# A change to a kernel

A Trainium2 kernel in Tile for eight cores. Each change is traced through the code before it is run; then its result is given, and at the end why.

## The inputs

From the reference program:

~~~python
kernel_name = 'mk_adj_resnorm_d1_adj_512_66fe6e'
~~~

The reference program's inputs, by name, type and shape, before any split over the cores:

~~~text
x: bfloat16 [128, 128, 512]
adj: bfloat16 [128, 128, 128]
L0_gnn_W1: bfloat16 [1024, 512]
L0_gnn_b1: bfloat16 [1024]
L0_gnn_gamma: bfloat16 [1024]
L0_gnn_beta: bfloat16 [1024]
L0_gnn_W2: bfloat16 [512, 1024]
L0_gnn_b2: bfloat16 [512]
~~~

## The kernel

This version passes the check below.

~~~python
import numpy as np
from concourse import bass, mybir
from concourse.libnrt import PhysicalAddress, get_dma_mask_from_physical, logical_to_physical_core_id
N_CORES = 8
G = 16
C = 128
D = 512
HID = 1024
HT = HID // 128
DK = D // 128
GROUPS = [2] * 7 + [1, 1]
SENDS = [(2 * k, 2, 0, 512) for k in range(3)] + [(g, 1, 0, 512) for g in range(6, 15)] + [
    (15, 1, 0, 256), (15, 1, 256, 256)]
N_DRAM = 3
EPS = 1e-5
FLT_MIN = 1.1754943508222875e-38
def input_shard_spec():
    m = ("core_a", "core_b", "hbm")
    return {
        "x": (m, None, None),
        "adj": (m, None, None),
        "L0_gnn_W2": (m, None),
    }
def kernel(tc, ins, outs):
    nc = tc.nc
    bf = mybir.dt.bfloat16
    f32 = mybir.dt.float32
    AF = mybir.ActivationFunctionType
    OP = mybir.AluOpType
    AX = mybir.AxisListType
    ET = mybir.EngineType
    x, adj = ins["x"], ins["adj"]
    w1, w2 = ins["L0_gnn_W1"], ins["L0_gnn_W2"]
    b1, b2 = ins["L0_gnn_b1"], ins["L0_gnn_b2"]
    gamma, beta = ins["L0_gnn_gamma"], ins["L0_gnn_beta"]
    out = outs[0]
    recv_dram = [nc.dram_tensor(f"recv_d{k}", (7, SENDS[k][1], C, D), bf) for k in range(N_DRAM)]
    from contextlib import ExitStack
    with ExitStack() as es:
        P = lambda name, bufs=1: es.enter_context(tc.sbuf_pool(name=name, bufs=bufs))
        const = P("const")
        recvp = P("recvp")
        ap_ = P("ap", 2)
        axp = P("axp", 2)
        rtp = P("rtp", 2)
        r2p = P("r2p", 2)
        xpp = P("xpp", 2)
        tp = P("tp", 3)
        zp = P("zp", 3)
        resp = P("resp", 3)
        smp = P("smp", 3)
        PS = lambda name, bufs: es.enter_context(tc.psum_pool(name=name, bufs=bufs))
        ps_u = PS("ps_u", 2)
        ps_z = PS("ps_z", 2)
        ps_y = PS("ps_y", 1)
        ps_p = PS("ps_p", 2)
        ps_s = PS("ps_s", 1)
        recv = [None] * N_DRAM + [
            recvp.tile([128, 7, SENDS[k][1], SENDS[k][3]], bf, name=f"recv{k}") for k in range(N_DRAM, len(SENDS))
        ]
        xt = const.tile([128, G, D], bf, name="xt")
        adjt = const.tile([128, 4, 512], bf, name="adjt")
        wb = const.tile([128, 4, 128], bf, name="wb")
        w1n = const.tile([128, 8, 512], bf, name="w1n")
        w1T = const.tile([128, 8, 4, 128], bf, name="w1T")
        w2n = const.tile([64, HID], bf, name="w2n")
        vecs = const.tile([24, 128], bf, name="vecs")
        vcol = const.tile([128, 24], f32, name="vcol")
        vcolb = const.tile([128, 24], bf, name="vcolb")
        b2n = const.tile([128, D], bf, name="b2n")
        b2h = const.tile([128, D], bf, name="b2h")
        gall = const.tile([128, 8, 576], bf, name="gall")
        ident = const.tile([128, 128], bf, name="ident")
        ident2 = const.tile([128, 128], bf, name="ident2")
        ones = const.tile([128, 128], bf, name="ones")
        ind = const.tile([128, 4], bf, name="ind")
        epst = const.tile([128, 1], f32, name="epst")
        AT = const.tile([128, G, 128], bf, name="AT")
        def load_adj(q):
            nc.sync.dma_start(out=adjt[:, q, :], in_=adj[4 * q:4 * q + 4].rearrange("g (p i) e -> (g p) (i e)", i=4))
        def load_wb(q0, q1):
            src = adj[:, 0, :].rearrange("(q g) e -> g q e", g=4)[:, q0:q1, :].unsqueeze(1).to_broadcast(
                [4, 32, q1 - q0, 128])
            nc.sync.dma_start(out=wb[:, q0:q1, :], in_=src)
        def load_w1(c):
            nc.sync.dma_start(out=w1n[:, 2 * c:2 * c + 2, :],
                              in_=w1[256 * c:256 * c + 256, :].rearrange("(t p) d -> p t d", p=128))
        def load_x(eng, g0, n):
            eng.dma_start(out=xt[:, g0:g0 + n, :], in_=x[g0:g0 + n].rearrange("g c d -> c g d"))
        es2 = ExitStack()
        es2.enter_context(tc.manual_schedule())
        load_adj(0)
        load_wb(0, 1)
        load_w1(0)
        load_x(nc.sync, 0, 2)
        load_w1(1)
        nc.sync.dma_start(out=w2n[:], in_=w2[:, :])
        load_w1(2)
        load_w1(3)
        load_x(nc.sync, 2, 2)
        load_adj(1)
        load_wb(1, 2)
        nc.sync.dma_start(out=b2n[:], in_=b2[:].unsqueeze(0).to_broadcast([128, D]))
        for q in (2, 3):
            load_adj(q)
            load_wb(q, q + 1)
        nc.vector.memset(ones[:], 1.0)
        nc.gpsimd.affine_select(
            out=ident[:], in_=ones[:], compare_op=OP.is_equal, fill=0.0, base=0,
            pattern=[[-1, 128]], channel_multiplier=1)
        nc.vector.memset(epst[:], EPS)
        for i, v in enumerate((b1, gamma, beta)):
            nc.gpsimd.dma_start(out=vecs[8 * i:8 * i + 8, :], in_=v[:].rearrange("(t p) -> t p", p=128))
        nc.gpsimd.affine_select(
            out=ident2[:], in_=ones[:], compare_op=OP.is_equal, fill=0.0, base=0,
            pattern=[[-1, 128]], channel_multiplier=1)
        nc.gpsimd.tensor_scalar(out=ident2[:], in0=ident2[:], scalar1=2.0, scalar2=None, op0=OP.mult)
        nc.vector.memset(ind[:], 0.0)
        for g in range(4):
            nc.vector.memset(ind[32 * g:32 * g + 32, g:g + 1], 1.0)
        warm = smp.tile([128, 1], f32, name="warm")
        nc.scalar.activation(warm[:], epst[:], AF.Sqrt)
        groups = [list(range(8))]
        shared = [gall[:]] + [r[:] for r in recv if r is not None] + [r[:] for r in recv_dram]
        n_steps = len(GROUPS)
        starts = [sum(GROUPS[:k]) for k in range(n_steps)]
        with tc.collective(replica_groups=groups, shared_outs=shared, sems=1 + len(SENDS)) as cc:
            def a_pre(q):
                H = ap_.tile([128, 4, 128], bf, name="H")
                a = adjt[:, q, :].rearrange("k (i e) -> k i e", i=4)
                nc.vector.tensor_scalar(out=H[:], in0=a, scalar1=0.0, scalar2=None, op0=OP.not_equal)
                prod = ap_.tile([128, 4, 128], bf, name="prod", bufs=1)
                dsum = smp.tile([128, 4], f32, name="dsum")
                for i in range(4):
                    nc.vector.scalar_tensor_tensor(out=prod[:, i, :], in0=a[:, i, :], scalar=0.0, in1=wb[:, q, :],
                                                   op0=OP.not_equal, op1=OP.mult, accum_out=dsum[:, i:i + 1])
                dn = smp.tile([128, 4], f32, name="dn")
                nc.vector.tensor_scalar(out=dn[:], in0=dsum[:], scalar1=FLT_MIN, scalar2=None, op0=OP.max)
                nc.vector.reciprocal(dn[:], dn[:])
                nc.vector.scalar_tensor_tensor(out=dn[:], in0=dsum[:], scalar=0.0, in1=dn[:],
                                               op0=OP.is_gt, op1=OP.mult)
                Hd = ap_.tile([128, 4, 128], bf, name="Hd")
                for i in range(4):
                    nc.vector.tensor_scalar(out=Hd[:, i, :], in0=H[:, i, :], scalar1=dn[:, i:i + 1], scalar2=None,
                                            op0=OP.mult)
                return H, Hd
            def a_t1(H):
                pdeg = ps_s.tile([128, 4], f32, name="sp")
                for i in range(4):
                    nc.tensor.matmul(pdeg[:], lhsT=H[:, i, :], rhs=ind[:], start=(i == 0), stop=(i == 3))
                bi = smp.tile([128, 4], f32, name="bi")
                nc.vector.tensor_scalar(out=bi[:], in0=pdeg[:], scalar1=1.0, scalar2=None, op0=OP.max)
                nc.vector.reciprocal(bi[:], bi[:])
                pT = ps_p.tile([128, 2, 4, 128], bf, name="pp")
                for i in range(4):
                    nc.tensor.transpose(pT[:, 0, i, :], H[:, i, :], ident[:])
                htb = ap_.tile([128, 512], bf, name="htb")
                nc.scalar.copy(htb[:].rearrange("e (k i) -> e i k", i=4), pT[:, 0])
                return pT, htb, bi
            def a_t2(Hd, pT, bi, halves=1):
                for i in range(4):
                    nc.tensor.transpose(pT[:, 1, i, :], Hd[:, i, :], ident[:])
                hts = ap_.tile([128, 512], bf, name="hts")
                w = 4 // halves
                for h in range(halves):
                    gsl = slice(h * w, h * w + w)
                    nc.vector.tensor_tensor(
                        out=hts[:].rearrange("e (g p i) -> e i g p", g=4, i=4)[:, :, gsl],
                        in0=pT[:, 1].rearrange("e i (g p) -> e i g p", g=4)[:, :, gsl],
                        in1=bi[:, gsl].unsqueeze(1).unsqueeze(3).to_broadcast([128, 4, w, 32]), op=OP.mult)
                return hts
            def a_s(q, htb, hts, g0=0, g1=4):
                pS = ps_p.tile([128, g1 - g0, 128], f32, name="pp")
                for g in range(g0, g1):
                    cs = slice(128 * g, 128 * g + 128)
                    nc.tensor.matmul(pS[:, g - g0, :], lhsT=htb[:, cs], rhs=hts[:, cs], start=True, stop=True)
                nc.scalar.copy(AT[:, 4 * q + g0:4 * q + g1, :], pS[:])
            def w1_chunk(c, pool, name, engs):
                pw = pool.tile([128, 2, 4, 128], bf, name=name)
                for t in range(2):
                    for dk in range(DK):
                        nc.tensor.transpose(pw[:, t, dk, :], w1n[:, 2 * c + t, dk * 128:(dk + 1) * 128], ident[:])
                if engs == "a":
                    nc.scalar.copy(w1T[:, 2 * c:2 * c + 2], pw[:])
                else:
                    nc.vector.tensor_copy(w1T[:, 2 * c:2 * c + 2], pw[:])
            def ax_mm(g):
                px = ps_p.tile([128, DK, 128], f32, name="pp")
                for dk in range(DK):
                    nc.tensor.matmul(px[:, dk, :], lhsT=xt[:, g, dk * 128:(dk + 1) * 128],
                                     rhs=AT[:, g, :], start=True, stop=True)
                return px
            def build_ax(g0, n, engs):
                ax = axp.tile([128, DK, n, 128], bf, name="ax")
                for j in range(n):
                    px = ax_mm(g0 + j)
                    if engs[j] == "a":
                        nc.scalar.copy(ax[:, :, j, :], px[:])
                    else:
                        nc.vector.tensor_copy(ax[:, :, j, :], px[:])
                return ax
            H, Hd = a_pre(0)
            pT, htb, bi = a_t1(H)
            w1_chunk(0, ps_u, "pu", "a")
            hts = a_t2(Hd, pT, bi, 2)
            pv = ps_s.tile([128, 24], f32, name="sp")
            nc.tensor.matmul(pv[:], lhsT=vecs[:], rhs=ident[:24, :24], start=True, stop=True)
            nc.vector.tensor_copy(vcol[:], pv[:])
            nc.vector.tensor_copy(vcolb[:], pv[:])
            pg = ps_y.tile([128, 8, 64], bf, name="py")
            for t in range(HT):
                nc.tensor.transpose(pg[:, t, :], w2n[:, t * 128:(t + 1) * 128], ident[:64, :64])
            w2T = const.tile([128, 8, 64], bf, name="w2T")
            nc.vector.tensor_copy(w2T[:], pg[:])
            a_s(0, htb, hts, 0, 2)
            wg = tp.tile([128, 8, 64], f32, name="tt")
            nc.gpsimd.tensor_tensor(out=wg[:], in0=w2T[:],
                                    in1=vcol[:, 8:16].unsqueeze(2).to_broadcast([128, 8, 64]), op=OP.mult)
            ax = build_ax(0, GROUPS[0], "va")
            w1_chunk(1, ps_u, "pu", "v")
            def w2_mid():
                pb = ps_s.tile([128, 2, 64], f32, name="sp")
                for m in range(2):
                    for t in range(HT):
                        nc.tensor.matmul(pb[:, m, :],
                                         lhsT=vcolb[:, 8 * (m + 1) + t:8 * (m + 1) + t + 1].to_broadcast([128, 128]),
                                         rhs=w2T[:, t, :], start=(t == 0), stop=(t == HT - 1))
                gs = const.tile([128, 576], bf, name="gs")
                mean = const.tile([128, 64], f32, name="mean")
                nc.vector.tensor_scalar(out=mean[:], in0=pb[:, 0, :], scalar1=1.0 / HID, scalar2=None, op0=OP.mult)
                nc.vector.tensor_tensor(out=gs[:, 0:512].rearrange("p (t o) -> p t o", t=8), in0=wg[:],
                                        in1=mean[:].unsqueeze(1).to_broadcast([128, 8, 64]), op=OP.subtract)
                nc.vector.tensor_copy(gs[:, 512:576], pb[:, 1, :])
                inc = cc.remote_dma_broadcast_einops(
                    gall[:], gs[:], remote_sem=cc.sems[0], repeat="R p f -> S p R f")
                for g in range(4, G, 4):
                    load_x(nc.gpsimd, g, 4)
                nc.gpsimd.tensor_scalar(out=b2h[:], in0=b2n[:], scalar1=0.5, scalar2=None, op0=OP.mult)
                return inc
            def layer1(k, n, ax, hooks, rT, alt=None, dve=()):
                for t in range(HT):
                    pool, nm = alt if alt and t % 2 else (ps_u, "pu")
                    pu = pool.tile([128, n * 128], f32, name=nm)
                    for dk in range(DK):
                        nc.tensor.matmul(pu[:], lhsT=w1T[:, t, dk, :],
                                         rhs=ax[:, dk].rearrange("p a b -> p (a b)"),
                                         start=(dk == 0), stop=(dk == DK - 1))
                    if t in dve:
                        nc.vector.tensor_scalar(out=rT[:, t, :], in0=pu[:], scalar1=vcol[:, t:t + 1], scalar2=0.0,
                                                op0=OP.add, op1=OP.max)
                    else:
                        nc.scalar.activation(rT[:, t, :], pu[:], AF.Relu, bias=vcol[:, t:t + 1], scale=1.0)
                    if t in hooks:
                        hooks[t]()
                return rT, r2
            def trees_pool(n, rT):
                sl = r2p.tile([128, 2, 2, n * 128], bf, name="sl")
                if n > 1:
                    s1 = r2p.tile([128, 4, n * 128], bf, name="s1")
                    nc.gpsimd.tensor_tensor(out=s1[:], in0=rT[:, 0:4, :], in1=rT[:, 4:8, :], op=OP.add)
                    nc.gpsimd.tensor_tensor(out=sl[:, 0], in0=s1[:, 0:2, :], in1=s1[:, 2:4, :], op=OP.add)
                return sl
            def squares(rT, r2, hs=(0, 1)):
                for h in hs:
                    nc.scalar.activation(r2[:, 4 * h:4 * h + 4, :], rT[:, 4 * h:4 * h + 4, :], AF.Square)
            def trees(n, r2, sl, eng=None):
                eng = eng or nc.vector
                l1 = r2p.tile([128, 4, n * 128], bf, name="l1")
                eng.tensor_tensor(out=l1[:], in0=r2[:, 0:4, :], in1=r2[:, 4:8, :], op=OP.add)
                eng.tensor_tensor(out=sl[:, 1], in0=l1[:, 0:2, :], in1=l1[:, 2:4, :], op=OP.add)
            class Stats:
                def __init__(self, k, apart=False):
                    self.n = n = GROUPS[k]
                    self.st = [None, ps_s.tile([128, n], f32, name="sp")] if apart else \
                        ps_s.tile([128, 2, n], f32, name="sp")
                    if apart:
                        self.st[0] = ps_y.tile([128, n], f32, name="py")
                    else:
                        self.st = [self.st[:, m, :] for m in range(2)]
                    self.rstd = smp.tile([128, n], f32, name="rstd")
                def mm(self, m, src, cnt):
                    for j in range(self.n):
                        for t in range(cnt):
                            nc.tensor.matmul(self.st[m][:, j:j + 1], lhsT=src[:, t, j * 128:(j + 1) * 128],
                                             rhs=ones[:, 0:1], start=(t == 0), stop=(t == cnt - 1))
                def sums(self):
                    ms = smp.tile([128, self.n], f32, name="ms")
                    nc.vector.tensor_scalar(out=ms[:], in0=self.st[0][:, :], scalar1=1.0 / 32, scalar2=None, op0=OP.mult)
                    self.msq = smp.tile([128, self.n], f32, name="msq")
                    nc.vector.tensor_tensor(out=self.msq[:], in0=ms[:], in1=ms[:], op=OP.mult)
                def squares(self):
                    self.var = smp.tile([128, self.n], f32, name="var")
                    for j in range(self.n):
                        nc.vector.tensor_scalar(out=self.var[:, j:j + 1], in0=self.st[1][:, j:j + 1],
                                                scalar1=self.msq[:, j:j + 1], scalar2=0.0,
                                                op0=OP.subtract, op1=OP.max)
                def root(self):
                    nc.scalar.activation(self.var[:], self.var[:], AF.Sqrt, bias=epst[:], scale=1.0 / HID)
                def recip(self):
                    nc.vector.reciprocal(self.rstd[:], self.var[:])
            def stats(k, sl):
                st = Stats(k)
                st.mm(0, sl[:, 0], 2)
                st.mm(1, sl[:, 1], 2)
                st.sums()
                st.squares()
                st.root()
                st.recip()
                return st.rstd
            def z_mm(pz, rT, j, hooks):
                cs = slice(j * 128, (j + 1) * 128)
                for t in range(HT):
                    nc.tensor.matmul(pz[:], lhsT=rT[:, t, cs], rhs=gall[:, :, t * 64:(t + 1) * 64],
                                     start=(t == 0), stop=(t == HT - 1))
                    if (j, t) in hooks:
                        hooks[(j, t)]()
            def z_out(p, pz, rstd, j):
                zs = zp.tile([128, 8, 64], bf, name="zs")
                nc.vector.scalar_tensor_tensor(
                    out=zs[:], in0=pz[:].rearrange("p (a b) -> p a b", b=64), scalar=rstd[:, j:j + 1],
                    in1=gall[:, :, 512:576], op0=OP.mult, op1=OP.add)
                p.zss.append(zs)
            def layer2a(k, rT, rstd, p, hooks):
                for j in range(GROUPS[k]):
                    pz = ps_z.tile([128, D], f32, name="pz")
                    z_mm(pz, rT, j, hooks)
                    z_out(p, pz, rstd, j)
            class LastGraph:
                h = 256
                def __init__(self, k, rT):
                    self.g, self.rT = starts[k], rT
                    self.pzs, self.pys = [], []
                def z(self, i, hooks):
                    self.pzs.append(ps_z.tile([128, self.h], f32, name="pz"))
                    for t in range(HT):
                        nc.tensor.matmul(self.pzs[i][:], lhsT=self.rT[:, t, :],
                                         rhs=gall[:, 4 * i:4 * i + 4, t * 64:(t + 1) * 64],
                                         start=(t == 0), stop=(t == HT - 1))
                        if t in hooks:
                            hooks[t]()
                def pre(self, i):
                    g, h = self.g, self.h
                    self.pys.append(ps_p.tile([128, h], f32, name="pp"))
                    cs = slice(i * h, i * h + h)
                    nc.tensor.matmul(self.pys[i][:], lhsT=AT[:, g, :], rhs=gall[:, 4 * i:4 * i + 4, 512:576],
                                     start=True, stop=False)
                    nc.tensor.matmul(self.pys[i][:], lhsT=ident2[:], rhs=xt[:, g, cs], start=False, stop=False)
                    nc.tensor.matmul(self.pys[i][:], lhsT=ones[0:1, :], rhs=b2n[0:1, cs], start=False, stop=False)
                def zs0(self, rstd):
                    self.zs = zp.tile([128, D], bf, name="zs")
                    nc.vector.tensor_scalar(out=self.zs[:, 0:self.h], in0=self.pzs[0][:], scalar1=rstd[:], scalar2=None,
                                            op0=OP.mult)
                def out(self, rstd):
                    h, pys, pzs, zs = self.h, self.pys, self.pzs, self.zs
                    nc.scalar.activation(zs[:, h:D], pzs[1][:], AF.Copy, scale=rstd[:])
                    bs = smp.tile([128, 2, 6], f32, name="bs2")
                    for i in range(2):
                        nc.tensor.matmul(pys[i][:], lhsT=AT[:, self.g, :], rhs=zs[:, i * h:i * h + h],
                                         start=False, stop=True)
                        nc.vector.bn_stats(out=bs[:, i, :], in_=pys[i][:])
                    mv = smp.tile([128, 2], f32, name="mvl")
                    nc.vector.bn_aggr(out=mv[:], in_=bs[:])
                    sd = smp.tile([128, 1], f32, name="sd")
                    nc.scalar.activation(sd[:], mv[:, 1:2], AF.Sqrt, bias=epst[:])
                    nc.vector.reciprocal(sd[:], sd[:])
                    nm = smp.tile([128, 1], f32, name="nm")
                    nc.vector.scalar_tensor_tensor(out=nm[:], in0=mv[:, 0:1], scalar=-1.0, in1=sd[:],
                                                   op0=OP.mult, op1=OP.mult)
                    res = [resp.tile([128, 1, h], bf, name=f"resh{i}", bufs=1) for i in range(2)]
                    nc.scalar.activation(res[1][:, 0, :], pys[1][:], AF.Identity, bias=nm[:], scale=sd[:])
                    nc.vector.tensor_scalar(out=res[0][:, 0, :], in0=pys[0][:], scalar1=mv[:, 0:1], scalar2=sd[:],
                                            op0=OP.subtract, op1=OP.mult)
                    send(len(SENDS) - 2, res[0][:])
                    send(len(SENDS) - 1, res[1][:])
            class L2b:
                def __init__(self, k):
                    self.k, self.g0, self.n = k, starts[k], GROUPS[k]
                    self.zss, self.xps, self.ts = [], [], []
                    self.mv = smp.tile([128, self.n, 2], f32, name="mv")
                    self.nm = None
                def y(self, j, bn=True):
                    py = ps_y.tile([128, D], f32, name="py")
                    nc.tensor.matmul(py[:], lhsT=AT[:, self.g0 + j, :], rhs=self.zss[j][:].rearrange("p a b -> p (a b)"),
                                     start=True, stop=True)
                    tt = tp.tile([128, D], f32, name="tt")
                    nc.vector.scalar_tensor_tensor(out=tt[:], in0=self.xps[j][:], scalar=2.0, in1=py[:],
                                                   op0=OP.mult, op1=OP.add)
                    self.ts.append(tt)
                    if bn:
                        self.bn(j)
                def bn(self, j):
                    bs = smp.tile([128, 6], f32, name="bs")
                    nc.vector.bn_stats(out=bs[:], in_=self.ts[j][:])
                    nc.vector.bn_aggr(out=self.mv[:, j, :], in_=bs[:])
                def xp(self):
                    for j in range(self.n):
                        xp = xpp.tile([128, D], f32, name=f"xp{j}")
                        nc.gpsimd.tensor_tensor(out=xp[:], in0=xt[:, self.g0 + j, :], in1=b2h[:], op=OP.add)
                        self.xps.append(xp)
                def xpa(self, j):
                    g = self.g0 + j
                    pa = ps_s.tile([128, 1], f32, name="sp")
                    nc.tensor.matmul(pa[:], lhsT=AT[:, g, :], rhs=ones[:, 0:1], start=True, stop=True)
                    ah = smp.tile([128, 1], f32, name="ah")
                    nc.vector.tensor_scalar(out=ah[:], in0=pa[:], scalar1=0.5, scalar2=None, op0=OP.mult)
                    ab = xpp.tile([128, 8, 64], f32, name="ab", bufs=2)
                    nc.scalar.activation(ab[:], gall[:, :, 512:576], AF.Copy, scale=ah[:])
                    xp = xpp.tile([128, D], f32, name=f"xpa{g}", bufs=1)
                    nc.gpsimd.tensor_tensor(out=xp[:], in0=xt[:, g, :], in1=ab[:].rearrange("p a b -> p (a b)"), op=OP.add)
                    nc.gpsimd.tensor_tensor(out=xp[:], in0=xp[:], in1=b2h[:], op=OP.add)
                    self.xps.append(xp)
                def z_act(self, pz, rstd, j):
                    zs = zp.tile([128, 8, 64], bf, name="zs")
                    nc.scalar.activation(zs[:].rearrange("p a b -> p (a b)"), pz[:], AF.Copy, scale=rstd[:, j:j + 1])
                    self.zss.append(zs)
                def root(self, j):
                    self.sd = smp.tile([128, 1], f32, name="sd")
                    nc.scalar.activation(self.sd[:], self.mv[:, j, 1:2], AF.Sqrt, bias=epst[:])
                def norm(self, j):
                    nc.vector.reciprocal(self.sd[:], self.sd[:])
                    self.nm = nm = smp.tile([128, 1], f32, name="nm")
                    nc.vector.scalar_tensor_tensor(out=nm[:], in0=self.mv[:, j, 0:1], scalar=-1.0, in1=self.sd[:],
                                                   op0=OP.mult, op1=OP.mult)
                def res(self, j, eng):
                    if self.nm is None and eng == "a":
                        self.norm(j)
                    elif self.nm is None:
                        nc.vector.reciprocal(self.sd[:], self.sd[:])
                    nm, self.nm = self.nm, None
                    res = resp.tile([128, 1, D], bf, name="res1", bufs=4)
                    if eng == "v":
                        nc.vector.tensor_scalar(out=res[:, 0, :], in0=self.ts[j][:], scalar1=self.mv[:, j, 0:1],
                                                scalar2=self.sd[:], op0=OP.subtract, op1=OP.mult)
                    else:
                        nc.scalar.activation(res[:, 0, :], self.ts[j][:], AF.Identity, bias=nm[:], scale=self.sd[:])
                    send(self.g0 + j - 3, res[:])
                def fin(self):
                    n = self.n
                    sd = smp.tile([128, n], f32, name="sd")
                    nc.scalar.activation(sd[:], self.mv[:, :, 1], AF.Sqrt, bias=epst[:])
                    nc.vector.reciprocal(sd[:], sd[:])
                    nm = smp.tile([128, n], f32, name="nm")
                    nc.vector.scalar_tensor_tensor(out=nm[:], in0=self.mv[:, :, 0], scalar=-1.0, in1=sd[:],
                                                   op0=OP.mult, op1=OP.mult)
                    res = resp.tile([128, n, D], bf, name="res", bufs=2)
                    for j in range(n):
                        nc.scalar.activation(res[:, j, :], self.ts[j][:], AF.Identity, bias=nm[:, j:j + 1],
                                             scale=sd[:, j:j + 1])
                    send(self.k, res[:])
            def send(k, res):
                g0, n, c0, w = SENDS[k]
                sem = cc.sems[1 + k]
                by_rank = out[:, :, c0:c0 + w].rearrange("(r g) c d -> r g c d", g=G)[:, g0:g0 + n]
                for arm in tc.SwitchCoreId([ET.Pool, ET.SP], n=512):
                    rank = arm.logical % 8
                    base = arm.logical - rank
                    node = arm.node_id_4
                    p0 = logical_to_physical_core_id(base, node)
                    if rank != 0:
                        tgt = PhysicalAddress.from_phys(p0, node_id=node)
                        dst = recv[k][:, rank - 1] if recv[k] is not None else \
                            recv_dram[k][rank - 1].rearrange("n c d -> c n d")
                        cc.remote_dma(dst, res, remote_sem=sem, pid=tgt.pnc, routing_id=tgt.rid,
                                      dma_engine_mask=get_dma_mask_from_physical(arm.pa.phys, p0))
                    else:
                        total = sum(
                            bin(get_dma_mask_from_physical(logical_to_physical_core_id(base + r, node), p0)).count("1")
                            for r in range(1, 8))
                        src = recv[k][:] if recv[k] is not None else recv_dram[k][:]
                        cc.wait_inc(sem, total, acquire=[src])
                        if recv[k] is not None and n == 1:
                            nc.sync.dma_start(out=by_rank[1:8, 0].rearrange("r c d -> c r d"), in_=recv[k][:, :, 0, :])
                        else:
                            for r in range(1, 8):
                                if recv[k] is not None:
                                    nc.sync.dma_start(out=by_rank[r].rearrange("n c d -> c n d"), in_=recv[k][:, r - 1])
                                else:
                                    nc.sync.dma_start(out=by_rank[r], in_=recv_dram[k][r - 1])
                        nc.sync.dma_start(out=by_rank[0].rearrange("n c d -> c n d"), in_=res)
            state = {}
            inc = w2_mid()
            es2.close()
            tc.no_sync_barrier()
            prev, pend = None, None
            last = n_steps - 1
            def add(hk, key, fn):
                old = hk.get(key)
                hk[key] = (lambda: (old(), fn())) if old else fn
            def pre(q):
                state["H"] = a_pre(q)
            def tr(q):
                H, Hd = state["H"]
                pT, htb, bi = a_t1(H)
                state["hh"] = (htb, a_t2(Hd, pT, bi))
            for k in range(5):
                n = GROUPS[k]
                hk = {}
                nxt = L2b(k - 1) if k > 0 else None
                if k == 0:
                    add(hk, 0, lambda: w1_chunk(2, ps_z, "pz", "a"))
                    add(hk, 2, lambda: w1_chunk(3, ps_z, "pz", "v"))
                    add(hk, 4, lambda: a_s(0, htb, hts, 2, 4))
                else:
                    add(hk, 1, nxt.xp)
                if pend is not None:
                    add(hk, 0, lambda p=pend: p.y(0))
                    add(hk, 2, lambda p=pend: p.y(1))
                    add(hk, 7, lambda p=pend: p.fin())
                if k in (0, 2, 4):
                    add(hk, 5, lambda q=k // 2 + 1: pre(q))
                if k == 1:
                    add(hk, 1, lambda: tr(1))
                    add(hk, 6, lambda: a_s(1, *state["hh"]))
                if k == 3:
                    add(hk, 3, lambda q=(k + 1) // 2: a_s(q, *state["hh"]))
                rT = rtp.tile([128, HT, n * 128], bf, name="rT")
                r2 = r2p.tile([128, HT, n * 128], bf, name="r2")
                layer1(k, n, ax, hk, rT)
                if k == 0:
                    cc.wait_inc(cc.sems[0], inc, acquire=[gall[:]])
                if prev is not None:
                    rstd = stats(k - 1, prev[1])
                ax = build_ax(starts[k + 1], GROUPS[k + 1], "vv")
                squares(rT, r2)
                sl = trees_pool(n, rT)
                hz = {}
                if k in (2, 4):
                    add(hz, (0, 3), lambda q=k // 2 + 1: tr(q))
                if prev is None:
                    trees(n, r2, sl)
                else:
                    add(hz, (1, 2), lambda: trees(n, r2, sl))
                    layer2a(k - 1, prev[0], rstd, nxt, hz)
                    pend = nxt
                prev = (rT, sl, r2)
            tc.no_sync_barrier()
            with tc.manual_schedule():
                p6, p7 = L2b(6), L2b(7)
                for k in (5, 6):
                    n = GROUPS[k]
                    rT = rtp.tile([128, HT, n * 128], bf, name="rT")
                    r2 = r2p.tile([128, HT, n * 128], bf, name="r2")
                    nxt = L2b(k - 1)
                    st = Stats(k - 1)
                    def stat(st=st, sl=prev[1]):
                        st.mm(0, sl[:, 0], 2)
                        st.mm(1, sl[:, 1], 2)
                        st.sums()
                        st.squares()
                    hk = {}
                    add(hk, 0, stat)
                    add(hk, 1, lambda: (st.root(), pend.y(0), st.recip(), nxt.xp()))
                    add(hk, 3, lambda: (pend.root(0), pend.y(1, False), pend.res(0, "v"), pend.bn(1)))
                    if k == 5:
                        add(hk, 4, lambda: a_s(3, *state["hh"]))
                    layer1(k, n, ax, hk, rT)
                    pend.root(1)
                    pend.res(1, "a")
                    sl = trees_pool(n, rT)
                    ax = build_ax(starts[k + 1], GROUPS[k + 1], "vv")
                    squares(rT, r2)
                    hz = {}
                    if k == 5:
                        add(hz, (0, 4), lambda: p6.xpa(0))
                        add(hz, (1, 2), lambda: trees(n, r2, sl))
                    else:
                        l16 = r2p.tile([128, 4, 256], bf, name="l1")
                        nc.gpsimd.tensor_tensor(out=l16[:], in0=r2[:, 0:4, :], in1=r2[:, 4:8, :], op=OP.add)
                        add(hz, (0, 4), lambda: p6.xpa(1))
                        add(hz, (1, 4), lambda: (nxt.y(0), nxt.root(0)))
                    layer2a(k - 1, prev[0], st.rstd, nxt, hz)
                    pend = nxt
                    prev = (rT, sl, r2)
                p5 = pend
                rT6, sl6, r26 = prev
                p5.res(0, "v")
                p7.xpa(0)
                rT7 = rtp.tile([128, HT, 128], bf, name="rT")
                r27 = r2p.tile([128, HT, 128], bf, name="r2")
                hk = {}
                add(hk, 2, lambda: p5.y(1))
                add(hk, 5, lambda: p5.root(1))
                layer1(7, 1, ax, hk, rT7, (ps_p, "pp"))
                px8 = ax_mm(15)
                pz = ps_z.tile([128, D], f32, name="pz")
                st6 = Stats(6, True)
                def rest6():
                    st6.mm(1, l16, 4)
                    st6.squares()
                    st6.root()
                z_mm(pz, rT6, 0, {(0, 1): lambda: (st6.mm(0, sl6[:, 0], 2), st6.sums()), (0, 3): rest6})
                squares(rT7, r27, (0,))
                st6.recip()
                p6.z_act(pz, st6.rstd, 0)
                squares(rT7, r27, (1,))
                p5.res(1, "v")
                ax8 = axp.tile([128, DK, 1, 128], bf, name="ax")
                nc.vector.tensor_copy(ax8[:, :, 0, :], px8[:])
                pz = ps_z.tile([128, D], f32, name="pz")
                hz = {}
                add(hz, (1, 2), lambda: p6.y(0))
                def do7():
                    state["st7"] = st = Stats(7)
                    st.mm(0, rT7, HT)
                    st.mm(1, r27, HT)
                    st.sums()
                    st.squares()
                add(hz, (1, 6), do7)
                z_mm(pz, rT6, 1, hz)
                st7 = state["st7"]
                p6.z_act(pz, st6.rstd, 1)
                p6.root(0)
                st7.root()
                p6.res(0, "a")
                st7.recip()
                pz = ps_z.tile([128, D], f32, name="pz")
                z_mm(pz, rT7, 0, {(0, 3): lambda: p6.y(1)})
                p7.z_act(pz, st7.rstd, 0)
                p6.root(1)
                p6.res(1, "v")
                rT8 = rtp.tile([128, HT, 128], bf, name="rT")
                r28 = r2p.tile([128, HT, 128], bf, name="r2")
                hk = {}
                lg = LastGraph(8, rT8)
                add(hk, 1, lambda: lg.pre(0))
                add(hk, 3, lambda: p7.y(0))
                add(hk, 5, lambda: lg.pre(1))
                layer1(8, 1, ax8, hk, rT8, (ps_z, "pz"))
                for hs in (slice(0, 6), slice(6, 8)):
                    nc.vector.tensor_tensor(out=r28[:, hs, :], in0=rT8[:, hs, :], in1=rT8[:, hs, :], op=OP.mult)
                p7.root(0)
                st8 = Stats(8, True)
                def sums8():
                    st8.mm(0, rT8, HT)
                    st8.sums()
                    p7.norm(0)
                def rest8():
                    st8.mm(1, r28, HT)
                    st8.squares()
                    st8.root()
                    p7.res(0, "a")
                    st8.recip()
                lg.z(0, {2: sums8, 4: rest8})
                lg.zs0(st8.rstd)
                lg.z(1, {})
                lg.out(st8.rstd)
~~~

## The check

Each version is built for the chip and then run in the instruction-level simulator with its race detector on. The run must end, and the outputs must be finite and agree with the reference within bounds. A version can fail by a data race, a semaphore race, a deadlock, NaN or inf, wrong values, a read of memory that it has not written, or a refusal by the build. The simulator fills memory that was never written with NaN and refuses most reads of bytes that still belong to an earlier tile. Tile gives a tile its slot at its first write; tiles of one tag take their slots in the order in which the code first writes them, while other ready work may be reordered; a deadlock over slots is found when the kernel is built.

## Change 1, to the kernel above

~~~diff
--- before.py
+++ after.py
@@ -253,13 +253,13 @@
                     if t in hooks:
                         hooks[t]()
                 return rT, r2
-            def trees_pool(n, rT):
+            def trees_pool(n, rT, both=True):
                 sl = r2p.tile([128, 2, 2, n * 128], bf, name="sl")
-                if n > 1:
-                    s1 = r2p.tile([128, 4, n * 128], bf, name="s1")
-                    nc.gpsimd.tensor_tensor(out=s1[:], in0=rT[:, 0:4, :], in1=rT[:, 4:8, :], op=OP.add)
+                s1 = r2p.tile([128, 4, n * 128], bf, name="s1")
+                nc.gpsimd.tensor_tensor(out=s1[:], in0=rT[:, 0:4, :], in1=rT[:, 4:8, :], op=OP.add)
+                if both:
                     nc.gpsimd.tensor_tensor(out=sl[:, 0], in0=s1[:, 0:2, :], in1=s1[:, 2:4, :], op=OP.add)
-                return sl
+                return sl, s1
             def squares(rT, r2, hs=(0, 1)):
                 for h in hs:
                     nc.scalar.activation(r2[:, 4 * h:4 * h + 4, :], rT[:, 4 * h:4 * h + 4, :], AF.Square)
@@ -492,6 +492,7 @@
                 H, Hd = state["H"]
                 pT, htb, bi = a_t1(H)
                 state["hh"] = (htb, a_t2(Hd, pT, bi))
+            p6, p7 = L2b(6), L2b(7)
             for k in range(5):
                 n = GROUPS[k]
                 hk = {}
@@ -506,13 +507,13 @@
                     add(hk, 0, lambda p=pend: p.y(0))
                     add(hk, 2, lambda p=pend: p.y(1))
                     add(hk, 7, lambda p=pend: p.fin())
-                if k in (0, 2, 4):
-                    add(hk, 5, lambda q=k // 2 + 1: pre(q))
+                if k in (0, 2, 3):
+                    add(hk, 5, lambda q=max(k, 1): pre(q))
                 if k == 1:
                     add(hk, 1, lambda: tr(1))
                     add(hk, 6, lambda: a_s(1, *state["hh"]))
-                if k == 3:
-                    add(hk, 3, lambda q=(k + 1) // 2: a_s(q, *state["hh"]))
+                if k in (3, 4):
+                    add(hk, 3, lambda q=k - 1: a_s(q, *state["hh"]))
                 rT = rtp.tile([128, HT, n * 128], bf, name="rT")
                 r2 = r2p.tile([128, HT, n * 128], bf, name="r2")
                 layer1(k, n, ax, hk, rT)
@@ -522,10 +523,13 @@
                     rstd = stats(k - 1, prev[1])
                 ax = build_ax(starts[k + 1], GROUPS[k + 1], "vv")
                 squares(rT, r2)
-                sl = trees_pool(n, rT)
+                sl, _ = trees_pool(n, rT)
                 hz = {}
-                if k in (2, 4):
-                    add(hz, (0, 3), lambda q=k // 2 + 1: tr(q))
+                if k == 4:
+                    p6.xpa(0)
+                    p6.xpa(1)
+                if k in (2, 3):
+                    add(hz, (0, 3), lambda q=k: tr(q))
                 if prev is None:
                     trees(n, r2, sl)
                 else:
@@ -535,7 +539,6 @@
                 prev = (rT, sl, r2)
             tc.no_sync_barrier()
             with tc.manual_schedule():
-                p6, p7 = L2b(6), L2b(7)
                 for k in (5, 6):
                     n = GROUPS[k]
                     rT = rtp.tile([128, HT, n * 128], bf, name="rT")
@@ -548,25 +551,23 @@
                         st.sums()
                         st.squares()
                     hk = {}
-                    add(hk, 0, stat)
-                    add(hk, 1, lambda: (st.root(), pend.y(0), st.recip(), nxt.xp()))
-                    add(hk, 3, lambda: (pend.root(0), pend.y(1, False), pend.res(0, "v"), pend.bn(1)))
-                    if k == 5:
-                        add(hk, 4, lambda: a_s(3, *state["hh"]))
+                    add(hk, 0, nxt.xp)
+                    add(hk, 1, lambda: pend.y(0))
+                    add(hk, 2, stat)
+                    add(hk, 3, lambda: (st.root(), pend.root(0), pend.y(1, False), st.recip(), pend.res(0, "v"),
+                                        pend.bn(1)))
                     layer1(k, n, ax, hk, rT)
+                    sl, s1 = trees_pool(n, rT, False)
                     pend.root(1)
                     pend.res(1, "a")
-                    sl = trees_pool(n, rT)
+                    nc.gpsimd.tensor_tensor(out=sl[:, 0], in0=s1[:, 0:2, :], in1=s1[:, 2:4, :], op=OP.add)
                     ax = build_ax(starts[k + 1], GROUPS[k + 1], "vv")
                     squares(rT, r2)
                     hz = {}
                     if k == 5:
-                        add(hz, (0, 4), lambda: p6.xpa(0))
+                        p7.xpa(0)
                         add(hz, (1, 2), lambda: trees(n, r2, sl))
                     else:
-                        l16 = r2p.tile([128, 4, 256], bf, name="l1")
-                        nc.gpsimd.tensor_tensor(out=l16[:], in0=r2[:, 0:4, :], in1=r2[:, 4:8, :], op=OP.add)
-                        add(hz, (0, 4), lambda: p6.xpa(1))
                         add(hz, (1, 4), lambda: (nxt.y(0), nxt.root(0)))
                     layer2a(k - 1, prev[0], st.rstd, nxt, hz)
                     pend = nxt
@@ -574,7 +575,8 @@
                 p5 = pend
                 rT6, sl6, r26 = prev
                 p5.res(0, "v")
-                p7.xpa(0)
+                l16 = r2p.tile([128, 4, 256], bf, name="l1")
+                nc.vector.tensor_tensor(out=l16[:], in0=r26[:, 0:4, :], in1=r26[:, 4:8, :], op=OP.add)
                 rT7 = rtp.tile([128, HT, 128], bf, name="rT")
                 r27 = r2p.tile([128, HT, 128], bf, name="r2")
                 hk = {}
~~~

### Trace

1. Hunks in order.
- `trees_pool` gains `both=True`, drops `if n > 1`, always writes `s1`, and returns `sl, s1` (pool r2p, tags `sl` and `s1`).
- `p6, p7 = L2b(6), L2b(7)` moves ahead of the first loop (tag `mv` of smp).
- `pre` now runs at k = 0, 2, 3 with q = max(k, 1).
- `a_s` runs at k = 3, 4 with q = k-1 (AT, tag `pp`).
- `p6.xpa(0)` and `p6.xpa(1)` run at k = 4, and `tr` at k = 2, 3 with q = k (tags `sp`, `ah`, `ab`, `xpa12`, `xpa13`).
- In the manual loop the hooks are reordered, `a_s(3)` is gone, `sl[:, 0]` is written after `pend.res(1, "a")`, and `p7.xpa(0)` moves to k = 5.
- `l16` moves after the loop and from gpsimd to vector (tag `l1`).

2. Does every caller of `trees_pool` take the pair? The callers are `sl, _ = trees_pool(n, rT)` for k = 0..4 and `sl, s1 = trees_pool(n, rT, False)` for k = 5, 6. Graphs 7 and 8 never call it. GROUPS[0..6] is 2, so dropping `if n > 1` adds no instruction and no new shape. With `both=False`, `sl` has no write inside the function; the printed `nc.gpsimd.tensor_tensor(out=sl[:, 0], ...)` comes later in the same iteration. Its first reader is `st.mm(0, sl[:, 0], 2)` in the next iteration, or `st6.mm(0, sl6[:, 0], 2)`. Both come after the write.

3. Could `s1` lose its slot before the delayed add? The tag has 2 slots, and only `pend.root(1)` and `pend.res(1, "a")` stand between its write and its read. Neither touches the tag. Pool runs s1, the send, then the sl add. The s1 add waits for the relu of t = 7, which does not wait on Pool's send. On rank 0 the wait in `send` is met by other ranks' remote DMAs, and those ranks wait there on nothing that rank 0 does in this loop. So the new order makes no cycle.

4. Does moving `L2b(6), L2b(7)` early take `mv` slots? The constructor calls only `smp.tile(...)`, with no write. A slot is given at the first write, which for these is `bn` inside `p6.y(0)` and `p7.y(0)`, after L2b(5). The order of first writes in `mv` is therefore 0, 1, ..., 7 as before, over 3 slots. The class is defined above the new line.

5. The adjacency pipeline by hand.
- k = 0: `pre(1)` at hook 5.
- k = 1: `tr(1)` at hook 1, `a_s(1)` at hook 6.
- k = 2: `pre(2)` at hook 5, `tr(2)` in layer2a at (0, 3).
- k = 3: `a_s(2)` at hook 3 reads the `hh` of tr(2); `pre(3)` at hook 5; `tr(3)` in layer2a.
- k = 4: `a_s(3)` at hook 3 reads the `hh` of tr(3).
`state["H"]` and `state["hh"]` are each consumed before being overwritten: a_s(2) at k = 3 is traced before tr(3). The lambdas fix q by default argument. `prev` is set for k ≥ 1, so layer2a does run the `hz` hooks at k = 2 and 3.

6. Is AT ready for each reader? `build_ax(8, 2)` at k = 3 follows a_s(2) in that k's layer1. `build_ax(10, 2)` at k = 4 is covered too. `build_ax(12, 2)` at k = 5 needs AT 12..13, from a_s(3) at k = 4. The new `p6.xpa(0)` and `p6.xpa(1)` read AT[:, 12] and AT[:, 13], written by `nc.scalar.copy(AT[:, 4 * q + g0:...])` at hook 3 of the same k. adjt and wb for q = 3 are loaded in the prologue.

7. Slots of `ap`, 2 each. H(3) reuses the slot of H(1), last read in tr(1). hts(3) reuses that of hts(1), last read by a_s(1) at k = 1. `prod` has one slot and is local to `a_pre`. In `pp`, pT(3) is written after both px tiles of build_ax at k = 3 and is freed by its own readers, so two slots suffice.

8. Do the xpa calls at k = 4 block on `sp` (one slot)? Order there: `stats(3, ...)` fills and reads its tile, then pa for 12, then pa for 13. Each pa is released by the vector op producing `ah`, which needs nothing later. No `tr` runs at k = 4, so pdeg is absent. `gall` was acquired at k = 0; b2h and xt were written or loaded in `w2_mid`. `ab` has 2 slots, each freed by a gpsimd add. GpSimd reads only SBUF here, as the Trainium skill's PSUM page demands; the PSUM tile pa is read by vector.

9. `p7.xpa(0)` at k = 5 reads AT[:, 14], ready since k = 4. Its pa follows Stats(4), whose PSUM was last read by `st.squares()` at hook 2. Its `ab` is the third of the tag and takes the slot of graph 12's, which Pool read long before. The ACT op for `ab` waits on vector's `ah`, queued behind build_ax copies whose matmuls precede pa on PE. The chain runs forward only. `xpa14` has one slot and one tile; `p7.xps` gets exactly one entry, since the later call was removed, and `p6.xps` gets two.

10. Does `nxt.xp` at hook 0, ahead of `pend.y(0)`, overwrite what y reads? Tags xp0 and xp1 have 2 slots. At k = 5, nxt is L2b(4) and pend is L2b(3); the slot taken is that of L2b(2), read at k = 4. At k = 6, L2b(5) takes L2b(3)'s, read at k = 5 hooks 1 and 3. The live pair fits, so Pool does not wait on a later vector read.

11. The hooks at k = 5, vector order: y(0) with bn; `sums` and `squares`; then y(1); recip; the reciprocal of sd and res(0); bn(1). ACT at hook 3: `st.root()` after var, then `pend.root(0)` after mv[:, 0], which hook 1 produced. `st.recip()` waits on the first ACT op, and `pend.res(0, "v")` on the second. `pend.y(1, False)` needs the single `py` slot, freed by y(0)'s vector read. `root(1)` replaces `self.sd` only after res(0) was traced, and it reads mv[:, 1] from bn(1). `st.rstd` is written before layer2a uses it.

12. Are late-bound names right? `pend` and `st` in the hook 1 and 3 lambdas are read while layer1 runs, before `pend = nxt`. `stat` binds `st` and `prev[1]` by default. `trees(n, r2, sl)` fires inside the same iteration. In k = 5 `stat` reads sl4, whose half 0 and half 1 were both written at k = 4; in k = 6 it reads sl5, likewise complete.

13. `l16` on vector reads `r26`, unpacked from `prev` one line above. r26 was filled by `squares(rT, r2)` at k = 6. The slot of `l1` taken is that of k = 4's tree, already read; r27 takes the r2 slot of k = 5, not r26's. The operands are bf16 SBUF starting at partition 0, so the quadrant warning of the Trainium skill's vector page is not met. The dtype matches the vector `trees`. `rest6` reads l16 at z_mm (0, 3), after this write. Half 1 of sl6 is never written and never read.

14. Space: tags and shapes are unchanged, so there is no growth. The builder's internals for tiles crossing `no_sync_barrier` are not printed, but rT, sl and pend's tiles cross it with tracked accesses in the same form.

15. Weighing: no fault was met. The riskiest new access is the read of AT 12..13 by `p6.xpa` at k = 4; `add(hk, 3, lambda q=k - 1: a_s(q, *state["hh"]))` closes it. What is left over is a slot wait in the reordered automatic part, for which no cycle was found. The forecast is a pass.

Verdict before the run: it passes the check (chance of passing: 88 in 100).

### Result

The version passed the check.

## Why change 1 passed

A near version read memory that it had not written, or went out of bounds:

~~~text
concourse.bass_interp.WorkerFailure: Worker process crashed during simulation: 1 (exit code 1), 2 (exit code 1), 3 (exit code 1), 4 (exit code 1), 5 (exit code 1), 6 (exit code 1), 7 (exit code 1), 8 (exit code 1)
Worker 1 raised RuntimeError: Attempt to read data for sbuf tensor AT_170 (id: 34) accessed memory that's uninitialized
(The other workers' errors are in this exception's `raised`, and on stderr.)
~~~

From that version to this one:

~~~diff
--- before.py
+++ after.py
@@ -508,11 +508,11 @@
                     add(hk, 2, lambda p=pend: p.y(1))
                     add(hk, 7, lambda p=pend: p.fin())
-                if k in (0, 2, 4):
-                    add(hk, 5, lambda q=k // 2 + 1: pre(q))
+                if k in (0, 2, 3):
+                    add(hk, 5, lambda q=max(k, 1): pre(q))
                 if k == 1:
                     add(hk, 1, lambda: tr(1))
                     add(hk, 6, lambda: a_s(1, *state["hh"]))
-                if k == 3:
-                    add(hk, 3, lambda q=(k + 1) // 2: a_s(q, *state["hh"]))
+                if k in (3, 4):
+                    add(hk, 3, lambda q=k - 1: a_s(q, *state["hh"]))
                 rT = rtp.tile([128, HT, n * 128], bf, name="rT")
                 r2 = r2p.tile([128, HT, n * 128], bf, name="r2")
@@ -526,9 +526,9 @@
                 sl, _ = trees_pool(n, rT)
                 hz = {}
-                if k in (1, 2, 3):
-                    p, j = ((p6, 0), (p6, 1), (p7, 0))[k - 1]
-                    p.xpa(j)
-                if k in (2, 4):
-                    add(hz, (0, 3), lambda q=k // 2 + 1: tr(q))
+                if k == 4:
+                    p6.xpa(0)
+                    p6.xpa(1)
+                if k in (2, 3):
+                    add(hz, (0, 3), lambda q=k: tr(q))
                 if prev is None:
                     trees(n, r2, sl)
@@ -557,6 +557,4 @@
                     add(hk, 3, lambda: (st.root(), pend.root(0), pend.y(1, False), st.recip(), pend.res(0, "v"),
                                         pend.bn(1)))
-                    if k == 5:
-                        add(hk, 4, lambda: a_s(3, *state["hh"]))
                     layer1(k, n, ax, hk, rT)
                     sl, s1 = trees_pool(n, rT, False)
@@ -568,4 +566,5 @@
                     hz = {}
                     if k == 5:
+                        p7.xpa(0)
                         add(hz, (1, 2), lambda: trees(n, r2, sl))
                     else:
~~~

The riskiest new access is the early `p6.xpa(0)` and `p6.xpa(1)`. `xpa` multiplies `lhsT=AT[:, g, :]`, and `starts[6]` is 12, so it reads AT[:, 12] and AT[:, 13]. Those slices have one writer, the `nc.scalar.copy(AT[:, 4 * q + g0:4 * q + g1, :], pS[:])` of `a_s(3, ...)`. In this version `add(hk, 3, lambda q=k - 1: a_s(q, *state["hh"]))` runs it at k = 4, inside `layer1`. The `if k == 4:` calls come after that call, and `p7.xpa(0)` (AT[:, 14]) waits until k = 5.

The feed moves with it: `pre(3)` and `tr(3)` go to k = 3, so `state["hh"]` holds graph block 3 when k = 4 begins.

The near version called `xpa` at `k in (1, 2, 3)`, while `a_s(3, ...)` still stood at k = 5. Its reads were written ahead of the only write, so no dependency could delay them. Its message names `AT_170` as uninitialized but not the reading instruction; likely it is the `pa` matmul for graph 12, at k = 1. The deciding rule comes from the stated check and this message: a read of bytes never written can be refused, as it was here, and a later write in the code does not help an earlier read.

On a chip. No chip run of this version is shown, and a pass in the simulator leaves that open.

The trace in hindsight. The forecast was right. Step 6 decided it: AT 12..13 written by `a_s(3)` at hook 3 of k = 4, before the `xpa` calls; step 9 did the same for AT[:, 14], and step 5 showed `hh` is block 3's by then.

One detail is false: step 13 says `r26` is unpacked "one line above" the `l16` code, but `p5.res(0, "v")` stands between `rT6, sl6, r26 = prev` and the `l16` line. Nothing rests on it, since the unpacking still comes first. The slot counts in steps 4 (eight `mv` tiles, 3 slots), 7, 10 and 13 hold on recounting.

The pass settles, for this build and the simulator, the doubts left by steps 14 and 15: tiles crossing `tc.no_sync_barrier()`, whose builder internals are not printed, and slot waits in the reordered automatic part. In step 3, the wait in `send` is weaker still: `cc.wait_inc` there itself holds no engine; it delays later accesses to the receive buffer.

To carry over. When a reader of a block-filled tile is moved to an earlier loop trip, find the trip that writes exactly those slices and check that the write, with the stages that feed it, is coded before the moved read.
